# Rotary, causal and context attention followed by routed expert feed-forward

A Trainium2 kernel in raw Bass, and a series of changes to it. Each change is traced through the code, then its result is given.

The kernel runs a software pipeline of bodies over eight batches, each body having 32 slots, in which the five engines follow the same slot numbering and are ordered only by counted semaphores. PE computes query-major scores into `psS` for the row maxima, key-major scores into `psK` for the exponentials, and the products with `V` into the single bank `psO`, three or four slots behind. ACT takes the exponentials and copies each finished group of four heads from `psO` to `U`; SP moves it into `packed` and `sums`. DVE takes the reciprocal of `sums`, SP broadcasts it through DRAM into `recipB`, and Pool multiplies it into `attn`. After the attention bodies, routed rows pass through sixteen experts, and the gated results are added to `X` and stored.

## The inputs

The reference program's inputs, by name, type and shape:

~~~text
x: float32 [8, 512, 256]
ctx_512: float32 [8, 512, 128]
L0_attn_W_qkv: float32 [768, 256]
L0_attn_b_qkv: float32 [768]
L0_attn_W_out: float32 [256, 256]
L0_attn_b_out: float32 [256]
L0_xattn_Wk: float32 [256, 256]
L0_xattn_bk: float32 [256]
L0_xattn_Wq: float32 [256, 256]
L0_xattn_bq: float32 [256]
L0_xattn_Wv: float32 [256, 256]
L0_xattn_bv: float32 [256]
L0_xattn_Wck: float32 [128, 256]
L0_xattn_bck: float32 [256]
L0_xattn_Wcq: float32 [256, 256]
L0_xattn_bcq: float32 [256]
L0_xattn_Wcv: float32 [128, 256]
L0_xattn_bcv: float32 [256]
L0_xattn_Wp: float32 [256, 256]
L0_xattn_bp: float32 [256]
L0_ffn_Wg: float32 [256, 16]
L0_ffn_w1: float32 [16, 256, 1024]
L0_ffn_w2: float32 [16, 1024, 256]
~~~

## The kernel

This version passes the check below. Parts that the changes do not touch are left out, as marked.

~~~python
from contextlib import ExitStack
import numpy as np
import concourse.bass as bass
from concourse import mybir
F32 = mybir.dt.float32
F16 = mybir.dt.float16
BF16 = mybir.dt.bfloat16
U32 = mybir.dt.uint32
ALU = mybir.AluOpType
ACT = mybir.ActivationFunctionType
AX_X = mybir.AxisListType.X
P = 128
NB, T, D, DC = 8, 512, 256, 128
H, HD = 16, 16
TT = T // P
FT = D // P
GH = 4
NG = H // GH
SLOTS = NG * TT * 2
S_UNITS = H * TT
RING_S = RING_K = 3
LEAD = 12
E, CAP, F = 16, NB * T // 16, 1024
FF = F // P
STACK = 96
MROWS = STACK + 2
MSCALE = 1024.0
SM_SCALE = HD ** -0.5
P_RING = 4
NEG = -1e30
LN_EPS = 1e-5
def q_from(kind, kt):
    return kt * P if kind == "B" else 0
class Body:
    def __init__(self, kind, prev, nxt, nx2, n, dn=0, route=False):
        self.kind, self.prev, self.nxt, self.nx2, self.route = kind, prev, nxt, nx2, route
        self.parity = n % 2
        self.fin = prev if prev in ("A", "C") else None
        self.n, self.dn = n, dn
        self.base, self.stride, self.i = {}, {}, 0
    def at(self, sem, k=0):
        return self.base[sem] + self.i * self.stride.get(sem, 0) + k if self.stride.get(sem, 0) \
            else self.base[sem] + k
    def batch(self, ahead=0):
        n = self.n + ahead
        if n < NB:
            return n + self.dn * self.i if self.dn else n
        b = (n - NB) // 2
        return b + (self.dn // 2) * self.i if self.dn else b
    def counts(self):
        c, run, prep, had = {}, self.kind is not None, self.nxt, self.prev is not None
        c["scores_q"] = c["max_done"] = (2 * (SLOTS - LEAD) if run else 0) + (2 * LEAD if prep else 0)
        groups = (3 if run else 0) + (1 if prep else 0)
# ... lines 54 to 64 left out
        c["recip_in"] = 16 * FT * int(had)
        c["attn_mul"] = int(self.prev == "C")
        c["jobs_done"] = len(self.jobs())
        ln = int(self.nx2 in ("A", "B"))
# ... lines 69 to 89 left out
    def av(self, t):
        kind = self.kind if t >= 3 else self.prev
        if not kind:
            return None
        half = (t + 1) % 2
        unit = (t - 3 - half) % SLOTS
        first = q_from(kind, unit % 8 // 2)
        q0, q1 = max(first, half * T // 2), (half + 1) * T // 2
        return (t < 3, unit, q0, q1, q0 == first) if q0 < q1 else None
    def av_count(self, t):
        return sum(self.av(i) is not None for i in range(t + 1))
    def jobs(self):
        out = []
# ... lines 103 to 115 left out
    def freed(self, idx):
        if idx < 0:
            return ("rope_in" if self.n < 0 else "negmax_rows" if self.kind else "route_dve"), 0
        _, name, j = self.jobs()[idx]
        if name == "proj":
            return ("rope_in" if self.nx2 == "A" else "lo_out"), j + 1
        if name == "negmax":
            return "negmax_rows", (j if j else 4) if self.kind else 1
        return {"xT": ("xT_out", j + 1), "ctxT": ("ctxT_out", 1), "zT": ("zT_out", j + 1), "v": ("v_out", 2 * j + 2),
                "out": ("x_out", j + 1), "logits": ("route_dve", 2),
                "count": ("route_dve", 12)}[name]
ROUTE_STEPS = 20
def plan():
    blocks = [
# ... lines 130 to 137 left out
        (1, [Body("C", "B", "B", "C", 9)]),
        (6, [Body("B", "C", "C", "B", 10, 2), Body("C", "B", "B", "C", 11, 2, route=True)]),
        (1, [Body("B", "C", "C", None, 22)]),
        (1, [Body("C", "B", None, None, 23, route=True)]),
        (1, [Body(None, "C", None, None, 24, route=True)]),
    ]
    total = {}
# ... lines 145 to 155 left out
def stretches(eng, blocks):
    for times, bodies in blocks:
        if times == 1:
            for b in bodies:
                yield b
        else:
            with eng.Fori(0, times) as i:
                for b in bodies:
                    b.i = i
                    yield b
                    b.i = 0
def need(eng, sem, value):
    if not isinstance(value, int) or value > 0:
        eng.wait_ge(sem, value)
def build(nc, a):
    blocks, total = plan()
    ctx = ExitStack()
    with ctx:
        def sb(name, shape, dt):
            return ctx.enter_context(nc.sbuf_tensor(name, shape, dt))
        def sem(name):
            return ctx.enter_context(nc.semaphore(name))
        parts_dram = nc.dram_tensor("parts_scratch", [2, 2, 2, D, T], F16).ap()
        recip_dram = nc.dram_tensor("recip_scratch", [H, T], F32).ap()
        rows_dram = nc.dram_tensor("rows_scratch", [E * CAP, D], F32).ap()
        expert_dram = nc.dram_tensor("expert_scratch", [E * CAP, D], F32).ap()
        psS = ctx.enter_context(nc.psum_tensor("psS", [P, RING_S, T], F32))
        psK = ctx.enter_context(nc.psum_tensor("psK", [P, RING_K, T], F32))
        psO = ctx.enter_context(nc.psum_tensor("psO", [P, T], F32))
        psM = ctx.enter_context(nc.psum_tensor("psM", [P, T], F32))
        X = sb("X", [P, NB, TT * D], F32)
        stack = sb("stack", [P, 2, 2, H * T], F16)
        probs = sb("probs", [P, P_RING, 2, T], F32)
        V = sb("V", [P, 2, TT, H * 2 * HD], F32)
# ... lines 190 to 192 left out
        U = sb("U", [P, 2, T], F32)
# ... lines 194 to 222 left out
        ident_h = sb("ident_h", [P, P], F16)
        negmax = sb("negmax", [P, 2, S_UNITS // NG], F32)
        mparts = sb("mparts", [P, TT, 2, GH], F16)
        mrows = sb("mrows", [2 * GH, T], F16)
# ... lines 227 to 258 left out
        def s_unit(b, t, j):
            u = 2 * (t + LEAD) + j
            later = u >= S_UNITS
            return later, u % S_UNITS, 2 * t + j if b.kind else 2 * t + j - 2 * (SLOTS - LEAD)
        def has_s(b, later):
            return b.nxt if later else b.kind
        def stack_of(parity, q_or_k):
            return stack[:, parity, q_or_k, :].rearrange("p (h t) -> p h t", h=H)
        def v_of(parity):
            return V[:, parity, :, :].rearrange("p k (h c) -> p k h c", h=H)
        def evacuated(b, t):
            if t == 2 and b.prev:
                return NG - 1
            return t // 8 - 1 if b.kind and t > 2 and t % 8 == 2 else None
        block = ctx.enter_context(nc.Block())
        @block.sync
        def _(sp):
# ... lines 276 to 278 left out
            sp.dma_start(wqkv, a["W_qkv_T"].rearrange("(k p) n -> p k n", p=P)).then_inc(w1_in0, 16)
            sp.dma_start(rope_cs, a["rope"].rearrange("s p t -> p s t")).then_inc(w1_in0, 16)
            for j, name in enumerate(("A_bq", "A_bk", "L0_xattn_bq", "L0_xattn_bk", "L0_xattn_bcq", "L0_xattn_bck")):
                src = a["L0_attn_b_qkv"][D * j:D * (j + 1)] if j < 2 else a[name]
                with nc.allow_non_contiguous_dma("a bias per feature, once"):
                    sp.dma_start(bias_qk[:, j, :], src.rearrange("(f p) -> p f", p=P)).then_inc(w1_in0, 16)
            for j, src in enumerate((a["L0_attn_b_qkv"][2 * D:3 * D], a["L0_xattn_bv"], a["L0_xattn_bcv"])):
                sp.dma_start(bias_v[:, j, :], src.rearrange("(o n) -> o n", o=1).to_broadcast([P, D])).then_inc(w1_in0, 16)
            for j, src in enumerate((a["L0_attn_b_out"], a["L0_xattn_bp"])):
                sp.dma_start(bias_o[:, j, :], src.rearrange("(o n) -> o n", o=1).to_broadcast([P, D])).then_inc(w1_in0, 16)
            for n in range(1, NB):
                sp.dma_start(X[:, n, :].rearrange("p (t d) -> p t d", t=TT),
                             a["x"][n].rearrange("(t p) d -> p t d", p=P)).then_inc(x_in, 16)
            sp.dma_start(wo1[:, :, :], a["W_out_T"].rearrange("(k p) n -> p k n", p=P)).then_inc(w_in, 16)
            for j, name in enumerate(("L0_xattn_Wq", "L0_xattn_Wk", "L0_xattn_Wv", "L0_xattn_Wcq")):
                sp.dma_start(wx[:, j, :, :], a[name].rearrange("(k p) n -> p k n", p=P)).then_inc(w_in, 16)
            sp.dma_start(wc[:, 0, :], a["L0_xattn_Wck"]).then_inc(w_in, 16)
            sp.dma_start(wc[:, 1, :], a["L0_xattn_Wcv"]).then_inc(w_in, 16)
            sp.dma_start(wp[:, :, :], a["L0_xattn_Wp"].rearrange("(k p) n -> p k n", p=P)).then_inc(w_in, 16)
            sp.dma_start(wg[:, :, :], a["L0_ffn_Wg"].rearrange("(k p) n -> p k n", p=P)).then_inc(w_in, 16)
            sp.wait_ge(zeroed, 1)
            for j in range(2):
                sp.dma_start(rows_dram.rearrange("(j p r) d -> j p (r d)", j=2, p=P)[j],
                             probs[:, :, :, :].rearrange("p r h t -> p (r h t)")).then_inc(rows_zero, 16)
            for b in stretches(sp, blocks):
                np_ = 1 - b.parity
                jobs = b.jobs()
                for t in range(SLOTS):
                    if t == 0 and b.nx2 == "C":
                        need(sp, s["ctxT_out"], b.at("ctxT_out"))
                        if b.n == 7:
                            sp.wait_ge(s["lo_out"], b.at("lo_out"))
                        sp.dma_start(ctx_sb, a["ctx"][bass.ds(b.batch(2), 1)].rearrange("o (t p) c -> p (o t) c", p=P)
                                     ).then_inc(s["ctx_in"], 16)
                    g = evacuated(b, t)
                    if g is not None:
                        mine = t > 2
                        k = (1 if b.prev else 0) + g + 1 if mine else 1
                        sp.wait_ge(s["av_out"], b.at("av_out", k))
                        if mine and g == 0:
                            need(sp, s["attn_out"], b.at("attn_out", int(b.prev is not None)))
                        for i in range(GH):
                            h = GH * g + i
                            sp.dma_start(packed[HD * (h % 8):HD * (h % 8 + 1), h // 8, :],
                                         U[32 * i:32 * i + HD, g % 2, :]).then_inc(s[f"packed_{g % 2}"], 16)
                            sp.dma_start(sums[8 * h:8 * h + 8, :],
                                         U[32 * i + HD:32 * i + HD + 1, g % 2, :]).then_inc(s[f"packed_{g % 2}"], 16)
                    if t == 5 and b.prev:
                        sp.wait_ge(s["recip_done"], b.at("recip_done", 1))
                        sp.dma_start(recip_dram.rearrange("h (c t) -> (h c) t", c=8), recip[:, :]).then_inc(s["recip_stored"], 16)
                        sp.wait_ge(s["recip_stored"], b.at("recip_stored", 16))
                        for ft in range(FT):
                            sp.dma_start(recipB[:, ft, :],
                                         recip_dram.rearrange("(f h o) t -> f h o t", f=FT, o=1)[ft].to_broadcast([8, HD, T])
                                         ).then_inc(s["recip_in"], 16)
                    if b.nxt and t == 2:
                        sp.wait_ge((stack_set0, stack_set1)[np_], 2)
                        sp.wait_ge(s["parts_stored"], b.at("parts_stored"))
                        for qk, slots in ((0, (0, 0, 1, 1)), (1, (0, 1, 0, 1))):
                            for j, part in enumerate(slots):
                                sp.dma_start(stack_of(np_, qk)[HD * j:HD * (j + 1), :, :],
                                             parts_dram[np_, qk, part].rearrange("(h d) t -> d h t", d=HD)
                                             ).then_inc(s["stack_in"], 16)
                    for slot, name, j in jobs:
                        if name != "proj":
                            continue
                        ft, qk = j // 2, j % 2
                        if b.nx2 == "A" and t == slot:
                            sp.wait_ge(s["rope_in"], b.at("rope_in", j + 1))
                            for o in range(2):
                                sp.dma_start(rope_s[o::2, :], rope_x[1 - o::2, j % 2, :]).then_inc(s["swap_in"], 16)
                        if t == slot + (3 if b.nx2 == "A" else 1):
                            sp.wait_ge(s["lo_out"], b.at("lo_out", j + 1))
                            sp.dma_start(parts_dram[b.parity, qk, :, ft * P:(ft + 1) * P, :].rearrange("s p t -> p s t"),
                                         parts[:, qk, ft, :, :]).then_inc(s["parts_stored"], 16)
                    if b.n == 23 and t == 16:
                        for c in range(2):
                            sp.dma_start(w1_sb[c], a["L0_ffn_w1"][c].rearrange("(k p) f -> p k f", p=P)).then_inc(w1_in[c], 16)
                            sp.dma_start(w2_sb[c], a["L0_ffn_w2"][c].rearrange("(k p) m -> p k m", p=P)).then_inc(w2_in[c], 16)
            sp.wait_ge(s["scattered"], total["scattered"])
            def load_rows(e, c):
                sp.dma_start(rows_sb[c], rows_dram[bass.ds(e * CAP, CAP), :].rearrange("(s p) m -> p s m", p=P)
                             ).then_inc(rows_in[c], 16)
            def store_out(e, c):
                need(sp, y_out, e + 1)
                sp.dma_start(expert_dram[bass.ds(e * CAP, CAP), :].rearrange("(s p) m -> p s m", p=P), eo_sb[c]
                             ).then_inc(eo_stored[c], 16)
# ... lines 366 to 373 left out
                    load_rows(i * 2 + 2 + c, c)
                    need(sp, y_done, i * 2 + c + 1)
                    sp.dma_start(w2_sb[c], a["L0_ffn_w2"][bass.ds(i * 2 + 2 + c, 1)].rearrange("o (k p) m -> p (o k) m", p=P)
                                 ).then_inc(w2_in[c], 16)
                    store_out(i * 2 + c, c)
            for c in range(2):
                store_out(E - 2 + c, c)
            for n in range(NB):
                sp.wait_ge(got_used, n * TT + TT)
                sp.dma_start(a["out"][n].rearrange("(t p) d -> p t d", p=P),
                             X[:, n, :].rearrange("p (t d) -> p t d", t=TT)).then_inc(out_stored, 16)
            sp.wait_ge(out_stored, 16 * NB)
        @block.tensor
        def _(pe):
            pe.wait_ge(cst_set, 7)
            pe.wait_ge(w1_in0, 16 * 13)
            for b in stretches(pe, blocks):
                np_ = 1 - b.parity
                jobs = b.jobs()
                for t in range(SLOTS):
                    av = b.av(t)
                    if av:
                        prev, unit, q0, q1, first = av
                        par = np_ if prev else b.parity
                        g, kt = unit // 8, unit % 8 // 2
                        if first:
                            need(pe, s["exp_done"], b.at("exp_done", 0 if prev else 2 * unit + 4))
                            if not prev and unit == 0:
                                pe.wait_ge(s["v_out"], b.at("v_out"))
                            if kt == 0:
                                need(pe, s["av_out"], b.at("av_out", int(b.prev is not None) + g))
                        for i in range(GH):
                            mm = nc.tensor.matmul(psO[32 * i:32 * i + 32, q0:q1], v_of(par)[:, kt, GH * g + i, :],
                                                  probs[:, (unit + i // 2) % P_RING, i % 2, q0:q1],
                                                  start=kt == 0 and q0 == 0, stop=kt == TT - 1, skip_group_check=True)
                        mm.then_inc(s["av_done"], 1)
                    def maxima(j):
                        later, u, k = s_unit(b, t, j)
                        kind = has_s(b, later)
                        if not kind:
                            return
                        par = np_ if later else b.parity
                        h, qt = u // TT, u % TT
                        if later and u == 0:
                            pe.wait_ge(s["stack_in"], b.at("stack_in", 128))
                        if u == 0 or u >= RING_S:
                            need(pe, s["max_done"], b.at("max_done", k - (RING_S - 1 if u else 0)))
                        n = (qt + 1) * P if kind == "B" else T
                        out = psS[:, u % RING_S, 0:n]
                        mm = nc.tensor.matmul(out, stack_of(par, 0)[0:STACK, h, qt * P:(qt + 1) * P],
                                              stack_of(par, 1)[0:STACK, h, 0:n], start=True, stop=kind != "B",
                                              skip_group_check=kind == "B")
                        if kind == "B":
                            mm = nc.tensor.matmul(psS[:, u % RING_S, n - P:n], ident_bf, mask_q, start=False, stop=True,
                                                  skip_group_check=True)
                        mm.then_inc(s["scores_q"], 1)
                    def exponents(i):
                        if not b.kind:
                            return
                        g, kt, w = t // 8, t % 8 // 2, 2 * t + i
                        if t % 8 == 0 and i == 0:
                            pe.wait_ge(s[f"negmax_in_{g % 2}"], b.at(f"negmax_in_{g % 2}", (0, 32, 32, 64)[g]))
                        if w == 0 or w >= RING_K:
                            need(pe, s["exp_done"], b.at("exp_done", w - RING_K + 1 if w else 0))
                        q0 = q_from(b.kind, kt)
                        h = GH * g + 2 * (t % 2) + i
                        mm = nc.tensor.matmul(psK[:, w % RING_K, q0:T],
                                              stack_of(b.parity, 1)[0:MROWS, h, kt * P:(kt + 1) * P],
                                              stack_of(b.parity, 0)[0:MROWS, h, q0:T],
                                              start=True, stop=b.kind != "B", skip_group_check=b.kind == "B")
                        if b.kind == "B":
                            mm = nc.tensor.matmul(psK[:, w % RING_K, q0:q0 + P], ident_bf, mask_k, start=False,
                                                  stop=True, skip_group_check=True)
                        mm.then_inc(s["scores_k"], 1)
                    maxima(0)
# ... lines 449 to 451 left out
                    for idx, (slot, name, j) in enumerate(jobs):
                        if slot != t:
                            continue
                        freed = b.freed(idx - 1)
                        need(pe, s[freed[0]], b.at(*freed))
                        if name == "xT" or name == "zT":
                            route = name == "zT"
                            ln_no = int(b.nx2 in ("A", "B")) + 1 if route else 1
# ... lines 460 to 466 left out
                        elif name == "proj":
# ... lines 468 to 473 left out
                            if b.nx2 == "C" and qk == 1:
                                pe.wait_ge(s["ctxT_out"], b.at("ctxT_out", 1))
                                mm = nc.tensor.matmul(psM[:, :], wc[:, 0, ft * P:(ft + 1) * P], ctxT, start=True, stop=True)
                            else:
                                for k in range(FT):
# ... lines 479 to 483 left out
                        elif name == "v":
                            for i in range(2):
                                tt = 2 * j + i
                                out = psM[:, i * D:(i + 1) * D]
                                if b.nxt == "C":
                                    mm = nc.tensor.matmul(out, ctxT[:, tt * P:(tt + 1) * P], wc[:, 1, :], start=True, stop=True)
                                    continue
                                for k in range(FT):
                                    w = wqkv[:, k, 2 * D:3 * D] if b.nxt == "A" else wx[:, 2, k, :]
# ... lines 493 to 526 left out
            def transpose_rows(c, loaded, free):
                pe.wait_ge(rows_in[c], loaded)
                need(pe, rowsT_out, free)
                for m in range(FT):
                    for st in range(2):
                        mm = nc.tensor.transpose(psR[c][:, m * CAP + st * P:m * CAP + (st + 1) * P],
                                                 rows_sb[c][:, st, m * P:(m + 1) * P], ident)
                mm.then_inc(rowsT_done, 1)
            def hidden(e, c, loaded):
                pe.wait_ge(w1_in[c], loaded)
                pe.wait_ge(rowsT_out, e + 1)
                for f2 in range(FF // 2):
                    need(pe, hid_out, e * 4 + f2 - 3)
                    for i in range(2):
                        f = 2 * f2 + i
                        for k in range(FT):
                            mm = nc.tensor.matmul(psH[f2][:, i * CAP:(i + 1) * CAP], w1_sb[c][:, k, f * P:(f + 1) * P],
                                                  rowsT[c][:, k, :], start=k == 0, stop=k == FT - 1)
                    mm.then_inc(hid_done, 1)
            def output(e, c, loaded, free):
                pe.wait_ge(w2_in[c], loaded)
                pe.wait_ge(hid_out, e * 4 + 4)
                need(pe, y_out, free)
                for st in range(2):
                    for f in range(FF):
                        mm = nc.tensor.matmul(psY[c][:, st * D:(st + 1) * D], hT[c][:, f, st * P:(st + 1) * P],
                                              w2_sb[c][:, f, :], start=f == 0, stop=f == FF - 1)
                mm.then_inc(y_done, 1)
# ... lines 555 to 574 left out
        def _(act):
            act.wait_ge(rows_zero, 32)
            act.wait_ge(w1_in0, 16 * 13)
            for b in stretches(act, blocks):
                np_ = 1 - b.parity
                jobs = b.jobs()
                for t in range(SLOTS):
                    g = evacuated(b, t)
                    if g is not None:
                        act.wait_ge(s["av_done"], b.at("av_done", b.av_count(t)))
                        if t == 2:
                            used = b.at("packed_1")
                        elif g % 2:
                            used = b.at("packed_1", 128 if b.prev else 0)
                        else:
                            used = b.at("packed_0", 64 * g)
                        need(act, s[f"packed_{g % 2}"], used)
                        nc.scalar.copy(U[:, g % 2, :], psO[:, :]).then_inc(s["av_out"], 1)
                    if b.kind:
                        q0 = q_from(b.kind, t % 8 // 2)
                        if t % 2 == 0:
                            need(act, s["av_done"], b.at("av_done", b.av_count(t)))
                        for i in range(2):
                            act.wait_ge(s["scores_k"], b.at("scores_k", 2 * t + i + 1))
                            nc.scalar.activation(probs[:, t % P_RING, i, q0:T], psK[:, (2 * t + i) % RING_K, q0:T], ACT.Exp,
                                                 scale=SM_SCALE).then_inc(s["exp_done"], 1)
                    for idx, (slot, name, j) in enumerate(jobs):
# ... lines 602 to 644 left out
            def out_rows(e, c):
                act.wait_ge(rowsT_done, e + 1)
                need(act, hid_done, e * 4 - 4)
                nc.scalar.copy(rowsT[c].rearrange("p m s -> p (m s)"), psR[c]).then_inc(rowsT_out, 1)
            def out_y(e, c, stored):
                act.wait_ge(y_done, e + 1)
                need(act, eo_stored[c], stored)
                nc.scalar.copy(eo_sb[c].rearrange("p s m -> p (s m)"), psY[c]).then_inc(y_out, 1)
# ... lines 653 to 666 left out
        def _(dve):
# ... lines 668 to 711 left out
            for b in stretches(dve, blocks):
                np_ = 1 - b.parity
                jobs = b.jobs()
                ln = int(b.nx2 in ("A", "B"))
                for t in range(SLOTS):
                    if b.nx2 == "B" and t == 3:
                        need(dve, s["x_out"], b.at("x_out"))
                    if b.route and t == 12:
                        need(dve, s["x_out"], b.at("x_out", 2 if b.fin else 0))
                    for j in range(2):
                        later, u, k = s_unit(b, t, j)
                        kind = has_s(b, later)
                        if not kind:
                            continue
                        g = u // (S_UNITS // NG)
                        n = (u % TT + 1) * P if kind == "B" else T
                        if u % (S_UNITS // NG) == 0:
                            need(dve, s["negmax_split"], b.at("negmax_split", t // 8 if b.kind else 0))
                        dve.wait_ge(s["scores_q"], b.at("scores_q", k + 1))
                        nc.vector.tensor_reduce(negmax[:, g % 2, u % 16:u % 16 + 1], psS[:, u % RING_S, 0:n], AX_X, ALU.max,
                                                negate=True).then_inc(s["max_done"], 1)
                    if (b.kind and t in (4, 12, 20)) or (b.nxt and t == 28):
                        g = (t // 8 + 1) % NG
                        k = t // 8 + 1 if b.kind else 1
                        done = 2 * (t - 4) + 8 if b.kind else 16
                        view = negmax[:, g % 2, :].rearrange("p (h q) -> p q h", h=GH)
                        dve.wait_ge(s["max_done"], b.at("max_done", done))
                        need(dve, s["negmax_rows"], b.at("negmax_rows", k - 1))
                        nc.vector.tensor_scalar(mparts[:, :, 0, :], view, 1.0 / MSCALE, None, ALU.mult
                                                ).then_inc(s["negmax_hi"], 1)
                        dve.wait_ge(s["negmax_hi"], b.at("negmax_hi", k))
                        nc.vector.scalar_tensor_tensor(out=mparts[:, :, 1, :], in0=view, scalar=1.0 / MSCALE,
                                                       in1=mparts[:, :, 0, :], op0=ALU.mult, op1=ALU.subtract
                                                       ).then_inc(s["negmax_split"], 1)
                    if t == 5 and b.prev:
                        dve.wait_ge(s["packed_0"], b.at("packed_0"))
                        dve.wait_ge(s["packed_1"], b.at("packed_1", 128))
                        need(dve, s["recip_stored"], b.at("recip_stored"))
                        nc.vector.reciprocal(recip[:, :], sums[:, :]).then_inc(s["recip_done"], 1)
                    if ln and t in range(3, 7):
                        if b.nx2 == "A" and t == 3:
                            dve.wait_ge(*((x0_in, 16) if b.n == -2 else (x_in, 16 * (NB - 1))))
                        layernorm(b, b.batch(2), t, 3, 1)
                    if b.n == -2 and t == 7:
                        nc.vector.memset(stack[64:96, 1, :, :], 0.0).then_inc(stack_set1, 1)
                        nc.vector.memset(stack[96:98, 1, 1, :], MSCALE).then_inc(stack_set1, 1)
                    for idx, (slot, name, j) in enumerate(jobs):
                        if slot != t:
                            continue
                        done = b.at("jobs_done", idx + 1)
                        if name == "proj" and b.nx2 != "A":
                            ft, qk = j // 2, j % 2
                            dve.wait_ge(s["hi_out"], b.at("hi_out", j + 1))
                            nc.vector.scalar_tensor_tensor(
                                out=parts[:, qk, ft, 1, :], in0=psM[:, :],
                                scalar=bias_qk[:, 2 * "ABC".index(b.nx2) + qk, ft:ft + 1], in1=parts[:, qk, ft, 0, :],
                                op0=ALU.add, op1=ALU.subtract).then_inc(s["lo_out"], 1)
                        elif name == "v":
                            dve.wait_ge(s["jobs_done"], done)
                            for i in range(2):
                                tt = 2 * j + i
                                nc.vector.tensor_tensor(
                                    v_of(np_)[:, tt, :, 0:HD],
                                    psM[:, i * D:(i + 1) * D].rearrange("p (h c) -> p h c", h=H),
                                    bias_v[:, "ABC".index(b.nxt), :].rearrange("p (h c) -> p h c", h=H), ALU.add
                                ).then_inc(s["v_out"], 1)
                        elif name == "out":
                            dve.wait_ge(s["jobs_done"], done)
                            need(dve, s["x_bias"], b.at("x_bias", 0))
# ... lines 781 to 786 left out
                    if b.route:
                        layernorm(b, b.batch(-1) if b.kind is None else b.batch(-2), t, 12, ln + 1)
                        step = [2 * 0]
                        def chain(ins, k):
                            ins.then_inc(s["route_dve"], 1)
                            dve.wait_ge(s["route_dve"], b.at("route_dve", k))
                        def wide(j):
                            return rt[:, j, :].rearrange("p (t e) -> p t e", e=E)
                        def over(j):
                            return rs[:, j, :, None].to_broadcast([P, TT, E])
                        gb = b.batch(-1) if b.kind is None else b.batch(-2)
                        idx = [i for i, job in enumerate(jobs) if job[1] == "logits"][0]
                        if t == 22:
# ... lines 800 to 834 left out
            def relu(e, c):
                for f2 in range(FF // 2):
                    dve.wait_ge(hid_done, e * 4 + f2 + 1)
                    if f2 == 0:
                        need(dve, y_done, e - 1)
                    nc.vector.tensor_scalar(hT[c][:, 2 * f2:2 * f2 + 2, :].rearrange("p f s -> p (f s)"), psH[f2],
                                            0.0, None, ALU.max).then_inc(hid_out, 1)
            relu(0, 0)
            relu(1, 1)
            with dve.Fori(0, E // 2 - 1) as i:
                for c in range(2):
                    relu(i * 2 + 2 + c, c)
            for n in range(NB):
                dve.wait_ge(got_in[n % P_RING], 16 * TT * (n // P_RING + 1))
                for tt in range(TT):
                    xs = X[:, n, tt * D:(tt + 1) * D]
                    nc.vector.scalar_tensor_tensor(out=xs, in0=got[:, n % P_RING, tt * D:(tt + 1) * D],
                                                   scalar=gates[:, n, tt:tt + 1], in1=xs, op0=ALU.mult, op1=ALU.add
                                                   ).then_inc(got_used, 1)
        @block.gpsimd
        def _(pool):
            pool.wait_ge(misc_set, 2)
            pool.wait_ge(w1_in0, 16 * 13)
            def rstd_of(b, k):
                need(pool, s["ln_var"], b.at("ln_var", k))
                nc.gpsimd.tensor_tensor(rstd[:, :], lnt[:, 6, :], minus_half[:, :], ALU.pow).then_inc(s["ln_rstd"], 1)
            for b in stretches(pool, blocks):
                jobs = b.jobs()
                ln = int(b.nx2 in ("A", "B"))
                for t in range(SLOTS):
                    if ln and t == 4:
                        rstd_of(b, 1)
                    if ln and t == 7:
                        need(pool, s["ln_out"], b.at("ln_out", 1))
                        xs = X[:, bass.ds(b.batch(2), 1), :].rearrange("p o (t d) -> p (o t) d", t=TT)
                        bo = bias_o[:, 0 if b.nx2 == "A" else 1, None, :].to_broadcast([P, TT, D])
                        nc.gpsimd.tensor_tensor(xs, xs, bo, ALU.add).then_inc(s["x_bias"], 1)
                    if t == 6 and b.prev:
                        pool.wait_ge(s["recip_in"], b.at("recip_in", 16 * FT))
                        need(pool, s["x_out"], b.at("x_out"))
                        pool.wait_ge(s["packed_0"], b.at("packed_0"))
                        pool.wait_ge(s["packed_1"], b.at("packed_1", 128))
                        if b.prev == "C":
                            nc.gpsimd.tensor_tensor(packed[:, :, :], packed[:, :, :], recipB[:, :, :], ALU.mult
                                                    ).then_inc(s["attn_mul"], 1)
                            pool.wait_ge(s["attn_mul"], b.at("attn_mul", 1))
                            nc.gpsimd.tensor_tensor(attn[:, :, :], attn_b, packed[:, :, :], ALU.add
                                                    ).then_inc(s["attn_out"], 1)
                        else:
                            dst = attn[:, :, :] if b.prev == "A" else attn_b
                            nc.gpsimd.tensor_tensor(dst, packed[:, :, :], recipB[:, :, :], ALU.mult
                                                    ).then_inc(s["attn_out"], 1)
                    for slot, name, j in jobs:
                        if name == "proj" and b.nx2 == "A":
                            if t == slot + 1:
                                pool.wait_ge(s["rope_in"], b.at("rope_in", j + 1))
                                need(pool, s["rope_out"], b.at("rope_out", j))
                                nc.gpsimd.tensor_tensor(rope_c, rope_x[:, j % 2, :], rope_cs[:, 0, :], ALU.mult
                                                        ).then_inc(s["rope_cos"], 1)
                                pool.wait_ge(s["rope_cos"], b.at("rope_cos", j + 1))
                                pool.wait_ge(s["swap_in"], b.at("swap_in", 32 * (j + 1)))
                                nc.gpsimd.tensor_tensor(rope_s, rope_s, rope_cs[:, 1, :], ALU.mult
                                                        ).then_inc(s["rope_sin"], 1)
                            if t == slot + 2:
                                pool.wait_ge(s["hi_out"], b.at("hi_out", j + 1))
                                nc.gpsimd.tensor_tensor(parts[:, j % 2, j // 2, 1, :], rope_s, parts[:, j % 2, j // 2, 0, :],
                                                        ALU.subtract).then_inc(s["lo_out"], 1)
                    if b.route and t == 13:
                        rstd_of(b, ln + 1)
                    if b.route and t == 28:
                        pool.wait_ge(rows_zero, 32)
                        pool.wait_ge(s["index_out"], b.at("index_out", 1))
# ... lines 907 to 921 left out
def _constants():
# ... lines 923 to 927 left out
    number = np.tile(np.arange(E, dtype=np.float32), (P, TT))
# ... lines 929 to 935 left out
def kernel(**inputs):
# ... lines 937 to 951 left out
    for name, v in arrays.items():
        feed[f"in_{name}_dram"] = v
        aps[name] = nc.dram_tensor(f"in_{name}_dram", v.shape, _mybir.dt.from_np(v.dtype), kind="ExternalInput").ap()
    aps["out"] = nc.dram_tensor("out_0_dram", (NB, T, D), _mybir.dt.from_np(_np.dtype("float32")), kind="ExternalOutput").ap()
# ... lines 956 to 959 left out
~~~

## The check

Each version is built for the chip and then run in the instruction-level simulator with its race detector on. The run must end, and the outputs must be finite and agree with the reference within bounds. A version can fail by a data race (a PSUM bank conflict among them), a semaphore race, a deadlock, NaN or inf, wrong values, a read of memory that it has not written, or a refusal by the build. The simulator fills memory that was never written with NaN and refuses most reads of bytes that still belong to an earlier tile.

## Change 1, to the kernel above

~~~diff
--- before.py
+++ after.py
@@ -310,9 +310,11 @@
                             sp.wait_ge(s["lo_out"], b.at("lo_out"))
                         sp.dma_start(ctx_sb, a["ctx"][bass.ds(b.batch(2), 1)].rearrange("o (t p) c -> p (o t) c", p=P)
                                      ).then_inc(s["ctx_in"], 16)
-                    g = evacuated(b, t)
-                    if g is not None:
-                        mine = t > 2
+                    for g in range(NG):
+                        mine = g < NG - 1 and b.kind and t == 8 * g + 9
+                        prev = g == NG - 1 and b.prev and t == 1
+                        if not (mine or prev):
+                            continue
                         k = (1 if b.prev else 0) + g + 1 if mine else 1
                         sp.wait_ge(s["av_out"], b.at("av_out", k))
                         if mine and g == 0:
@@ -323,7 +325,7 @@
                                          U[32 * i:32 * i + HD, g % 2, :]).then_inc(s[f"packed_{g % 2}"], 16)
                             sp.dma_start(sums[8 * h:8 * h + 8, :],
                                          U[32 * i + HD:32 * i + HD + 1, g % 2, :]).then_inc(s[f"packed_{g % 2}"], 16)
-                    if t == 5 and b.prev:
+                    if t == 4 and b.prev:
                         sp.wait_ge(s["recip_done"], b.at("recip_done", 1))
                         sp.dma_start(recip_dram.rearrange("h (c t) -> (h c) t", c=8), recip[:, :]).then_inc(s["recip_stored"], 16)
                         sp.wait_ge(s["recip_stored"], b.at("recip_stored", 16))
~~~

The change has SP issue the `packed` and `sums` copies one slot earlier in its order, and the `recip` store and `recipB` loads at slot 4 instead of 5. Two things are to be checked: whether ACT can reach each `av_out` increment without a transfer that SP issues after waiting for it, and whether DVE can reach `recip_done` at slot 5 without any transfer that SP issues after that wait.

ACT copies `U` for group 3 at slot 2 and for groups 0, 1 and 2 at slots 10, 18 and 26. Each copy waits on `av_done` from PE and on a `packed` count: `packed_1` at base, `packed_0` at base, `packed_1` at base + 128 (at base without `b.prev`), `packed_0` at base + 128. The base counts belong to earlier bodies. The two sets of 128 are eight transfers of 16 each, issued by SP at slots 1 and 9, ahead of its waits at slots 17 and 25. The move puts only the `proj` loops of slots 1, 9, 17 and 25 behind the `av_out` waits. A swap there is read by Pool at `slot + 1`, and ACT begins that slot with the `U` copy. A `parts_dram` store feeds the next body's stack loads. The `attn_out` wait, now at slot 9, asks for Pool's slot-6 multiply, whose transfers SP issues at slots 1 and 4.

DVE's reciprocal waits for `packed_0` at base, `packed_1` at base + 128 and `recip_stored` at base. The 128 come from SP's slot 1. Only slot 4's `proj` loop moves behind the `recip_done` wait; Pool reads its swap at slot 5, where DVE's reciprocal precedes that slot's jobs. `sums` is next written at slot 9, after the wait. Both waits can be met.

Verdict: it passes the check.

Result: the version passed the check.

## Change 2, on top of change 1

~~~diff
--- before.py
+++ after.py
@@ -325,7 +325,7 @@
                                          U[32 * i:32 * i + HD, g % 2, :]).then_inc(s[f"packed_{g % 2}"], 16)
                             sp.dma_start(sums[8 * h:8 * h + 8, :],
                                          U[32 * i + HD:32 * i + HD + 1, g % 2, :]).then_inc(s[f"packed_{g % 2}"], 16)
-                    if t == 4 and b.prev:
+                    if t == 5 and b.prev:
                         sp.wait_ge(s["recip_done"], b.at("recip_done", 1))
                         sp.dma_start(recip_dram.rearrange("h (c t) -> (h c) t", c=8), recip[:, :]).then_inc(s["recip_stored"], 16)
                         sp.wait_ge(s["recip_stored"], b.at("recip_stored", 16))
@@ -745,7 +745,7 @@
                         nc.vector.scalar_tensor_tensor(out=mparts[:, :, 1, :], in0=view, scalar=1.0 / MSCALE,
                                                        in1=mparts[:, :, 0, :], op0=ALU.mult, op1=ALU.subtract
                                                        ).then_inc(s["negmax_split"], 1)
-                    if t == 5 and b.prev:
+                    if t == 4 and b.prev:
                         dve.wait_ge(s["packed_0"], b.at("packed_0"))
                         dve.wait_ge(s["packed_1"], b.at("packed_1", 128))
                         need(dve, s["recip_stored"], b.at("recip_stored"))
@@ -871,7 +871,7 @@
                         xs = X[:, bass.ds(b.batch(2), 1), :].rearrange("p o (t d) -> p (o t) d", t=TT)
                         bo = bias_o[:, 0 if b.nx2 == "A" else 1, None, :].to_broadcast([P, TT, D])
                         nc.gpsimd.tensor_tensor(xs, xs, bo, ALU.add).then_inc(s["x_bias"], 1)
-                    if t == 6 and b.prev:
+                    if t == 5 and b.prev:
                         pool.wait_ge(s["recip_in"], b.at("recip_in", 16 * FT))
                         need(pool, s["x_out"], b.at("x_out"))
                         pool.wait_ge(s["packed_0"], b.at("packed_0"))
~~~

The change moves DVE's reciprocal to slot 4 and Pool's `attn` multiply to slot 5, and returns SP's `recip` store to slot 5. Two things are to be checked: whether `packed_1` can reach its count without DVE work that now follows the reciprocal, and whether `recip_in` can reach its count without Pool work that now follows the multiply.

The last 128 of `packed_1` are SP's eight slot-1 copies, which wait for one `av_out`. ACT raises it at slot 2, after the `av_done` of PE's slots 0 to 2 and `packed_1` at base. With `b.kind` set, PE's score matmuls before that point have k = 2t + j up to 3, so their ring wait asks `max_done` for at most base + 1, which DVE's first reduction of the body gives. The DVE work now behind the reciprocal is slot 4's `layernorm` step and jobs and slot 5's two reductions, k = 10 and 11. The chain to `packed_1` ends before them.

SP's two `recipB` loads at slot 5 give `recip_in` its `16 * FT` = 32. They need `recip_done`, from DVE's slot 4, and SP's own store. On the way, SP's slot-4 `proj` loop may store a rotary job of slot 1, whose `lo_out` Pool raises at slot 3. Pool work now behind the multiply is its slot-5 `proj` loop: a slot-4 job's products and a slot-3 job's `lo_out`, which SP awaits at slot 6. The loads therefore land while Pool waits at slot 5.

Verdict: it passes the check.

Result: the version passed the check.

## Change 3, to the kernel above

~~~diff
--- before.py
+++ after.py
@@ -405,7 +405,7 @@
                         for i in range(GH):
                             mm = nc.tensor.matmul(psO[32 * i:32 * i + 32, q0:q1], v_of(par)[:, kt, GH * g + i, :],
                                                   probs[:, (unit + i // 2) % P_RING, i % 2, q0:q1],
-                                                  start=kt == 0 and q0 == 0, stop=kt == TT - 1, skip_group_check=True)
+                                                  start=kt == 0, stop=kt == TT - 1, skip_group_check=True)
                         mm.then_inc(s["av_done"], 1)
                     def maxima(j):
                         later, u, k = s_unit(b, t, j)
~~~

The change sets `start` on every `psO` matmul with `kt == 0`, for the upper query half as well as the lower one. Two things are to be checked: whether the lower half's columns still accumulate their `kt == 0` product after the upper half's first matmul, and whether that first matmul overwrites what the previous group left in the upper columns.

`psO` is `[P, T]` in F32: 512 columns of 4 bytes, one 2 KiB bank, with head `i` on the 32 partitions from `32 * i`. For group 0, `av` gives `kt` 0 on columns 0:256 at slot 3, `kt` 0 on 256:512 at slot 4, and for kinds "A" and "C" `kt` 1 on 0:256 at slot 5. The Trainium skill's page "PSUM — Partial Sum Buffer" states that a group-opening matmul clears the written bits of the whole bank on its quadrants, whichever columns it writes, and that a later matmul overwrites where the bit is clear. Slot 4 now has `start` true, so it clears the bits slot 3 set. Slot 5 has `start` false and overwrites the `kt` 0 product; `kt` 2 and 3 add to what remains.

The upper columns are overwritten by slot 4 itself and their bits set, so slot 6 accumulates there correctly.

In "A" and "C", queries 0 to 255 lose keys 0 to 127; in "B", where `kt` 1 starts at column 128, queries 128 to 255 do. `sums` comes, through `U`, from the same bank, so `recip` normalises over the remaining keys, and `out` receives finite but wrong values.

Verdict: it gives wrong values.

Result: the version gave wrong values.

~~~text
output 0 (8, 512, 256): relative error 2.503e-01 (under 2e-2 is asked for); farthest at (5, 46, 189): -0.2496899664402008 for 14.04016399383545
~~~

## Change 4, to the kernel above

~~~diff
--- before.py
+++ after.py
@@ -743,7 +743,7 @@
                         nc.vector.scalar_tensor_tensor(out=mparts[:, :, 1, :], in0=view, scalar=1.0 / MSCALE,
                                                        in1=mparts[:, :, 0, :], op0=ALU.mult, op1=ALU.subtract
                                                        ).then_inc(s["negmax_split"], 1)
-                    if t == 5 and b.prev:
+                    if t == 4 and b.prev:
                         dve.wait_ge(s["packed_0"], b.at("packed_0"))
                         dve.wait_ge(s["packed_1"], b.at("packed_1", 128))
                         need(dve, s["recip_stored"], b.at("recip_stored"))
@@ -869,7 +869,7 @@
                         xs = X[:, bass.ds(b.batch(2), 1), :].rearrange("p o (t d) -> p (o t) d", t=TT)
                         bo = bias_o[:, 0 if b.nx2 == "A" else 1, None, :].to_broadcast([P, TT, D])
                         nc.gpsimd.tensor_tensor(xs, xs, bo, ALU.add).then_inc(s["x_bias"], 1)
-                    if t == 6 and b.prev:
+                    if t == 5 and b.prev:
                         pool.wait_ge(s["recip_in"], b.at("recip_in", 16 * FT))
                         need(pool, s["x_out"], b.at("x_out"))
                         pool.wait_ge(s["packed_0"], b.at("packed_0"))
~~~

The change moves DVE's reciprocal of `sums` from slot 5 to slot 4 and Pool's multiply into `attn` from slot 6 to slot 5, leaving SP's order as it is. Two things are to be checked: whether the waits on `packed_0` and `packed_1` still cover every write of `sums`, and whether SP can reach the `recipB` loads without Pool work that now follows the wait on `recip_in`.

`sums` has eight rows per head, and a group writes four heads with eight transfers, 128 counts together with `packed`. Groups 0 and 2 count on `packed_0`, groups 1 and 3 on `packed_1`. SP issues groups 0, 1 and 2 in the previous body, inside the base counts, and group 3 at slot 2 of this body, the added 128. The reciprocal still asks for base and base + 128, every count issued so far; the Trainium skill's page "DMA: Bandwidth & Descriptors" states that the full count means the data has landed. SP reaches slot 2 before this body's wait on `recip_done`, and next overwrites `sums` at slot 10, after that wait.

SP's `recipB` loads stand at slot 5, ahead of that slot's `proj` loop, and need `recip_done` from DVE's slot 4. In the `proj` loops up to slot 4, a rotary store waits for a job of slot 1 or earlier, whose `lo_out` Pool raises by slot 3; another kind's store waits for DVE's job of slot 3 or earlier. Pool's slot-5 `proj` loop, now behind the multiply, gives a slot-3 job's `lo_out`, awaited by SP at slot 6. `recip_in` reaches its 32.

Verdict: it passes the check.

Result: the version passed the check.

## Change 5, on top of change 2

~~~diff
--- before.py
+++ after.py
@@ -745,7 +745,7 @@
                         nc.vector.scalar_tensor_tensor(out=mparts[:, :, 1, :], in0=view, scalar=1.0 / MSCALE,
                                                        in1=mparts[:, :, 0, :], op0=ALU.mult, op1=ALU.subtract
                                                        ).then_inc(s["negmax_split"], 1)
-                    if t == 4 and b.prev:
+                    if t == 5 and b.prev:
                         dve.wait_ge(s["packed_0"], b.at("packed_0"))
                         dve.wait_ge(s["packed_1"], b.at("packed_1", 128))
                         need(dve, s["recip_stored"], b.at("recip_stored"))
@@ -871,7 +871,7 @@
                         xs = X[:, bass.ds(b.batch(2), 1), :].rearrange("p o (t d) -> p (o t) d", t=TT)
                         bo = bias_o[:, 0 if b.nx2 == "A" else 1, None, :].to_broadcast([P, TT, D])
                         nc.gpsimd.tensor_tensor(xs, xs, bo, ALU.add).then_inc(s["x_bias"], 1)
-                    if t == 5 and b.prev:
+                    if t == 6 and b.prev:
                         pool.wait_ge(s["recip_in"], b.at("recip_in", 16 * FT))
                         need(pool, s["x_out"], b.at("x_out"))
                         pool.wait_ge(s["packed_0"], b.at("packed_0"))
~~~

The change returns DVE's reciprocal to slot 5 and Pool's `attn` multiply to slot 6, while SP's `packed` and `sums` copies stay one slot early. Two things are to be checked: whether the `layernorm` step now ahead of the reciprocal can finish without `recip_done`, and whether `attn_out` can rise without any transfer that SP issues after waiting for it at slot 9.

DVE's slot-4 call `layernorm(b, b.batch(2), t, 3, 1)` now comes before the reciprocal. Its exchange with Pool is `rstd_of(b, 1)`: Pool waits for `ln_var` and raises `ln_rstd` at its slot 4. Pool's wait on `recip_in` stands at slot 6, so the root is computed before Pool depends on the reciprocal. The input is ordered at DVE's slot 3, by `x0_in` or `x_in` for "A" and by `x_out` at base for "B", all from transfers outside the bodies or from earlier bodies. The step completes with `recip_done` still at base.

Pool raises `attn_out` at slot 6 after `recip_in` at base + 32, `x_out` at base, `packed_0` at base and `packed_1` at base + 128. SP issues the 32 at slot 5 and the 128 at slot 1; the base counts are earlier bodies'. Pool's rotary work ahead of the multiply, in slots up to 5, belongs to jobs of slot 4 or earlier, whose swaps SP issues in those same slots. SP's wait at slot 9 follows all of them, and behind it lie group 0's copies and slot 9's `proj` loop. `attn_out` therefore rises, and `packed` is rewritten only after Pool has read it.

Verdict: it passes the check.

Result: the version passed the check.
